# A change to a kernel

A Trainium2 kernel in raw Bass. Each change is traced through the code before it is run; then its result is given, and at the end why.

## The inputs

From the reference program:

~~~python
kernel_name = 'mk_cond_seq_d1_seqx_r4_61c717'
~~~

The reference program's inputs, by name, type and shape:

~~~text
x: float32 [128, 64, 256]
cond_2048: float32 [128, 512]
mask_BxSx1_fk1: float32 [128, 64, 1]
L0_cond_ln_w: float32 [256]
L0_cond_ln_b: float32 [256]
L0_cond_Wq: float32 [256, 256]
L0_cond_bq: float32 [256]
L0_cond_Wk: float32 [256, 256]
L0_cond_bk: float32 [256]
L0_cond_Wv: float32 [256, 256]
L0_cond_bv: float32 [256]
L0_cond_W_emb: float32 [512, 512]
L0_cond_b_emb: float32 [512]
L0_cond_ln2_w: float32 [256]
L0_cond_ln2_b: float32 [256]
L0_cond_W_out: float32 [256, 256]
L0_cond_b_out: float32 [256]
~~~

## The kernel

This version passes the check below. Parts that the changes do not touch are left out, as marked.

~~~python
import numpy as np
import concourse.bass as bass
from concourse import mybir
from contextlib import ExitStack
def build_layer(nc, x, x_t, cond_t, columns_in, b_qvk, mask_rows, wq, wk, wv, w_emb, w_out, b_out, out):
    fp32 = mybir.dt.float32
    f32r = mybir.dt.float32r
    ALU = mybir.AluOpType
    ACT = mybir.ActivationFunctionType
    AX = mybir.AxisListType
    P = 128
    ROWS, D = x.shape
    BATCH, SEQ = mask_rows.shape
    HEADS = 8
    DH = D // HEADS
    C = D // P
    HC = HEADS // C
    GT = 512
    G = ROWS // GT
    T = GT // P
    GB = GT // SEQ
    E = cond_t.shape[0]
    EC = E // P
    AW = DH + 1
    EPS = 1e-5
    ctx = ExitStack()
    with ctx:
        def sb(name, shape, dt=fp32):
            return ctx.enter_context(nc.sbuf_tensor(name, shape, dt))
        def sem(name):
            return ctx.enter_context(nc.semaphore(name))
# ... lines 32 to 34 left out
        w_k_hi = sb("w_k_hi", [P, C, D], f32r)
        w_k_lo = sb("w_k_lo", [P, C, D], f32r)
        w_o_hi = sb("w_o_hi", [P, C, D], f32r)
        w_o_lo = sb("w_o_lo", [P, C, D], f32r)
        bo_all = sb("bo_all", [P, D])
        ident = sb("ident", [P, P])
        mod_scale = sb("mod_scale", [P, C, BATCH])
        mod_shift = sb("mod_shift", [P, C, BATCH])
        off = sb("off", [P, 2, GT])
        neg_half = sb("neg_half", [P, T])
        small = sb("small", [P, 6 * C + ROWS // P])
        lnw, lnb, ln2w, ln2b = (small[:, n * C:n * C + C] for n in range(4))
        b_e = small[:, 4 * C:6 * C]
        mask_c = small[:, 6 * C:]
        emb = sb("emb", [P, 2 * C, BATCH])
        brow = sb("brow", [1, 3 * D])
        fold = sb("fold", [P, C, P])
        inv_row = sb("inv_row", [1, P])
        xstat = sb("xstat", [P, T, 6])
        xmv = sb("xmv", [P, T, 2])
        xr = sb("xr", [P, 8, T])
        xr_rows = sb("xr_rows", [P, 32])
        xhat = sb("xhat", [P, T, D])
        xt_raw = sb("xt_raw", [P, 2, C, GT])
        rows = sb("rows", [P, 2, GT])
        rows_dram = nc.dram_tensor("rows_dram", (2, 2, GT), fp32).ap()
        xt_hi = sb("xt_hi", [P, C, GT], f32r)
        xt_lo = sb("xt_lo", [P, C, GT], f32r)
        kmax = sb("kmax", [P, C, GB])
        k_t = sb("k_t", [P, 2, C, GT])
        qmax = sb("qmax", [P, T, HEADS])
        q_s = sb("q_s", [P, 2, T, D])
        v_s = sb("v_s", [P, 2, T, HEADS, AW])
        e_k = sb("e_k", [P, T, D])
        kv = sb("kv", [P, GB, C, AW])
        rk = sb("rk", [P, 2, GB // 2, C])
        q_t = sb("q_t", [P, C, GT])
        rq = sb("rq", [P, T * C, HC])
        y_s = sb("y_s", [P, T, D])
        ystat = sb("ystat", [P, T, 6])
        ymv = sb("ymv", [P, T, 2])
        yr = sb("yr", [P, 4, T])
        z_s = sb("z_s", [P, C, GT])
        th = sb("th", [P, C, GT])
        th_of = [th[:, 0, :], th[:, 1, :]]
        h_s = sb("h_s", [P, C, GT])
        h_hi = sb("h_hi", [P, C, GT], f32r)
        h_lo = sb("h_lo", [P, C, GT], f32r)
        z_t = q_s[:, 0, :, :].rearrange("p (c t) d -> p c (t d)", c=C)
        th_t = k_t[:, 0, :, :]
# ... lines 85 to 90 left out
        w_e = [z_s, h_s]
        cond = th[:, 0, :].rearrange("p (c b) -> p c b", c=EC)
        tanh_c = th[:, 1, :].rearrange("p (c b) -> p c b", c=EC)
        def bank_pair(name):
            return ctx.enter_context(nc.psum_tensor(name, [P, 2, 512], fp32))
        by = ctx.enter_context(nc.psum_tensor("by", [P, HC, 512], fp32))
        be = [by[:, 0, :], by[:, 1, :]]
        bt = [by[:, 2, :], by[:, 3, :]]
        bk = bank_pair("bk")
        bv = bank_pair("bv")
        bk_ = [bk[:, 0, :], bk[:, 1, :]]
        bv_ = [bv[:, 0, :], bv[:, 1, :]]
        bqv = bv_ + bk_
        small_in = sem("small_in")
        brow_in = sem("brow_in")
        off_in = [sem("off_in0"), sem("off_in1")]
        wk_in = sem("wk_in")
        wqv_in = sem("wqv_in")
        wo_in = sem("wo_in")
        bo_in = sem("bo_in")
        cond_in = sem("cond_in")
        we_in = sem("we_in")
        off_d = sem("off_d")
        kadd_d = sem("kadd_d")
        x_in = [sem("x_in0"), sem("x_in1")]
        xt_in = [sem("xt_in0"), sem("xt_in1")]
        xrow_d = sem("xrow_d")
        rows_out = sem("rows_out")
        rows_in = sem("rows_in")
        xm_d = sem("xm_d")
        xs_d = sem("xs_d")
        x_first = [sem("x_first0"), sem("x_first1")]
        stored = sem("stored")
        pool_init = sem("pool_init")
        id_zero = sem("id_zero")
        fold_ready = sem("fold_ready")
        beta_done = sem("beta_done")
        tanh_c_ready = sem("tanh_c_ready")
        silu_c_ready = sem("silu_c_ready")
        emb_done = sem("emb_done")
        emb_out = sem("emb_out")
        setup_v = sem("setup_v")
        weights_ready = sem("weights_ready")
        wqv_scaled = sem("wqv_scaled")
        wqv_high = sem("wqv_high")
        mod_ready = sem("mod_ready")
        xstat_d = sem("xstat_d")
        xmv_d = sem("xmv_d")
        xr_d = sem("xr_d")
        xhat_d = sem("xhat_d")
        xt_d = sem("xt_d")
        hi_d = sem("hi_d")
        lo_d = sem("lo_d")
# ... lines 144 to 188 left out
        def wait(eng, s, n):
            if isinstance(n, int) and n <= 0:
                return
            eng.wait_ge(s, n)
        def wait_apart(eng, s, n):
            wait(eng, s, n)
            if not isinstance(n, int):
                eng.nop(nofuse=True)
        def steps(eng, body, tail, after_first=None):
            def at(i):
                body(i, i % 2, i + 1 < G, 0 <= i < G, 0 <= i - 1 < G, 0 <= i - 2 < G, i + 3 < G)
# ... lines 200 to 210 left out
        def last_turn(i):
            return isinstance(i, int) and i == G - 1
        L, M = G - 1, G - 2
        def half(s):
            return slice(s * GT // 2, s * GT // 2 + GT // 2)
        def yt_bank(g):
            return bk_ if isinstance(g, int) and g == M else bv_
        def by_batch(ap):
            return ap.rearrange("p c (b s) -> p c b s", s=SEQ)
        def mod_half(mod, s):
            b = L * GB + s * GB // 2
            return mod[:, :, b:b + GB // 2].unsqueeze(3).broadcast_to([P, C, GB // 2, SEQ])
        def shift(eng, g, c):
            z = z_s[:, c, :].rearrange("p (b s) -> p b s", s=SEQ)
            return eng.tensor_tensor(z, z, mod_shift[:, c, span(g, GB)].unsqueeze(2).broadcast_to([P, GB, SEQ]),
                                     ALU.add)
        def first(i):
            return isinstance(i, int) and i == 0
        xt_h = x_t.rearrange("(c p) n -> p c n", p=P)
        x_h = x.rearrange("(g t p) d -> g p t d", t=T, p=P)
        o_h = out.rearrange("(g t p) d -> g p t d", t=T, p=P)
        mask_g = mask_rows.rearrange("(g b) s -> g (b s)", b=GB)
        def group_of(tensor, g):
            return tensor[:, g:g + 1, :] if isinstance(g, int) else tensor[:, bass.ds(g, 1), :]
        def span(g, n):
            return slice(g * n, g * n + n) if isinstance(g, int) else bass.ds(g * n, n)
        @block.sync
        def _(sp):
            def load_x(g, parity):
                sp.dma_start(group_of(x_all, g).rearrange("p g (t d) -> p (g t) d", t=T),
                             x_h[span(g, 1)].rearrange("g p t d -> p (g t) d")).then_inc(x_in[parity], 16)
            def load_xt(g, parity):
                sp.dma_start(xt_raw[:, parity, :, :], xt_h[:, :, span(g, GT)]).then_inc(xt_in[parity], 16)
            def rows_stored(g, parity):
                wait(sp, xrow_d, g - 1)
                wait(sp, rows_in, 16 * g - 48)
                for n in range(4):
                    sp.dma_start(rows_dram[parity].rearrange("k (t p) -> (k t) p", p=P)[:, 32 * n:32 * n + 32],
                                 xr_rows[32 * n:32 * n + 2 * T, :]).then_inc(rows_out, 16)
            def rows_loaded(g, parity):
                wait(sp, rows_out, 64 * g - 64)
                wait(sp, xs_d, 2 * g - 4)
                sp.dma_start(rows[:, :, :].rearrange("p k n -> p (k n)").unsqueeze(1),
                             rows_dram[parity:parity + 1].rearrange("o k n -> o (k n)").unsqueeze(0)
                             .broadcast_to([P, 1, 2 * GT])).then_inc(rows_in, 16)
            def load_off(g, parity):
                sp.dma_start(off[:, parity, :].unsqueeze(1),
                             mask_g[span(g, 1)].unsqueeze(0).broadcast_to([P, 1, GT])).then_inc(off_in[parity], 16)
            for n in range(2):
                sp.dma_start(x_all[:, 0, 2 * n * D:2 * n * D + 2 * D].rearrange("p (t d) -> p t d", d=D),
                             x_h[0][:, 2 * n:2 * n + 2, :]).then_inc(x_first[n], 16)
            sp.dma_start(w_qv[:, :, 0:D], wq.rearrange("(c p) n -> p c n", p=P)).then_inc(wqv_in, 16)
            sp.dma_start(w_qv[:, :, D:2 * D], wv.rearrange("(c p) n -> p c n", p=P)).then_inc(wqv_in, 16)
            load_off(0, 0)
            load_x(1, 1)
            for n in range(2):
                sp.dma_start(w_e[n][:, :, :], w_emb[n * 2 * P:(n + 1) * 2 * P, :]
                             .rearrange("(c p) n -> p c n", p=P)).then_inc(we_in, 16)
            load_x(2, 0)
            sp.dma_start(w_o, w_out.rearrange("(c p) n -> p c n", p=P)).then_inc(wo_in, 16)
            sp.dma_start(bo_all[:, :], b_out[None, :].broadcast_to([P, D])).then_inc(bo_in, 16)
            load_off(1, 1)
            load_xt(2, 0)
            def store(g):
                wait(sp, res_d, 2 * g + 2)
                sp.dma_start(o_h[span(g, 1)].rearrange("g p t d -> p (g t) d"),
                             group_of(x_all, g).rearrange("p g (t d) -> p (g t) d", t=T)).then_inc(stored, 16)
            def body(i, par, N, F, B, O, S):
                if isinstance(i, int) and i < 0:
                    return
                if S:
                    wait(sp, xstat_d, 4 * i + 5)
                    load_x(i + 3, 1 - par)
                if N and not first(i):
                    wait(sp, kadd_d, 2 * i)
                    load_off(i + 1, 1 - par)
                if not (isinstance(i, int) and i + 2 >= G):
                    rows_stored(i + 2, par)
                if O and not (isinstance(i, int) and i < 3):
                    store(i - 3)
                if not (isinstance(i, int) and i + 2 >= G):
                    if not first(i):
                        if not (isinstance(i, int) and i < 2):
                            wait(sp, lo_d, 2 * i + 2)
                        load_xt(i + 2, par)
                    rows_loaded(i + 2, par)
            def store_half(s):
                sp.wait_ge(res_t[s], 1)
                sp.dma_start(o_h[L][:, 2 * s:2 * s + 2, :],
                             x_all[:, L, 2 * s * D:(2 * s + 2) * D].rearrange("p (t d) -> p t d", d=D)
                             ).then_inc(stored, 16)
            def tail():
                store(L - 2)
                store_half(0)
                store(M)
                store_half(1)
            steps(sp, body, tail)
            sp.wait_ge(stored, 16 * (G + 1))
        @block.gpsimd
        def _(pool):
            pool.memset(ident[:, :], 0.0).then_inc(id_zero, 1)
            pool.memset(neg_half[:, :], -0.5).then_inc(pool_init, 1)
            pool.wait_ge(id_zero, 1)
            pool.affine_select(out=ident[:, :], in_=ident[:, :], compare_op=ALU.not_equal, fill=1.0, base=0,
                               pattern=[[-1, P]], channel_multiplier=1).then_inc(pool_init, 1)
            pool.memset(inv_row[:, :], 1.0 / D).then_inc(pool_init, 1)
            pool.memset(v_s[:, :, :, :, DH:AW], 1.0).then_inc(pool_init, 1)
            pool.memset(xr[:, :, :], 0.0).then_inc(pool_init, 1)
            def k_shifted(c):
                pool.wait_ge(kmax_d, c + 1)
                kk = k_t[:, 0, c, :].rearrange("p (b s) -> p b s", s=SEQ)
                nc.gpsimd.tensor_tensor(kk, kk, kmax[:, c, :].unsqueeze(2).broadcast_to([P, GB, SEQ]),
                                        ALU.subtract).then_inc(ksub_d, 1)
            def shifts(g):
                for c in range(C):
                    wait(pool, zs_d, 2 * g + c + 1)
                    shift(nc.gpsimd, g, c).then_inc(z_d, 1)
            def h_low(g, c):
                wait(pool, hhi_d, 2 * g + c + 1)
                wait(pool, o_d, 2 * g)
                nc.gpsimd.tensor_tensor(h_lo[:, c, :], h_s[:, c, :], h_hi[:, c, :].bitcast(fp32),
                                        ALU.subtract).then_inc(hlo_d, 1)
            def x_scaled(g, parity, c):
                if c == 0:
                    wait(pool, rows_in, 16 * g - 16)
                    wait(pool, xt_in[parity], 8 * (g - parity))
                xc = xt_raw[:, parity, c, :]
                nc.gpsimd.tensor_tensor(xc, xc, rows[:, 0, :], ALU.mult).then_inc(xm_d, 1)
                wait(pool, xm_d, 2 * g + c - 3)
                nc.gpsimd.tensor_tensor(xc, xc, rows[:, 1, :], ALU.add).then_inc(xs_d, 1)
            def x_rstd(g):
                wait(pool, xhat_d, 4 * g if isinstance(g, int) and g < 3 else 2 * T)
                wait(pool, xrow_d, g - 2)
                wait_apart(pool, xmv_d, 4 * g + 4)
                nc.gpsimd.tensor_scalar(xr[:, 2, :], xmv[:, :, 1], 1.0, EPS, ALU.mult, ALU.add).then_inc(xr_d, 1)
                wait(pool, xr_d, 4 * g + 1)
                nc.gpsimd.tensor_tensor(xr[:, 0, :], xr[:, 2, :], neg_half[:, :], ALU.pow).then_inc(xr_d, 1)
                wait(pool, xr_d, 4 * g + 2)
                nc.gpsimd.tensor_tensor(xr[:, 3, :], xmv[:, :, 0], xr[:, 0, :], ALU.mult).then_inc(xr_d, 1)
                wait_apart(pool, xr_d, 4 * g + 3)
                nc.gpsimd.tensor_scalar(xr[:, 1, :], xr[:, 3, :], -1.0, 1.0, ALU.mult, ALU.add).then_inc(xr_d, 1)
            def y_scale(g):
                wait(pool, yhat_d, 4 * g)
                wait(pool, yve_d, 2 * g + 2)
                nc.gpsimd.tensor_tensor(yr[:, 1, :], yr[:, 0, :], neg_half[:, :], ALU.pow).then_inc(yr_d, 1)
                wait(pool, yr_d, 2 * g + 1)
                nc.gpsimd.tensor_tensor(yr[:, 3, :], yr[:, 2, :], yr[:, 1, :], ALU.mult).then_inc(yr_d, 1)
            def x_biased(g):
                if first(g):
                    pool.wait_ge(bo_in, 16)
                    pool.wait_ge(xhat_d, 4)
                wait(pool, xstat_d, 4 * g + 4)
                xg = group_of(x_all, g).rearrange("p g (t d) -> p (g t) d", t=T)
                nc.gpsimd.tensor_tensor(xg, xg, bo_all[:, :].unsqueeze(1).broadcast_to([P, T, D]),
                                        ALU.add).then_inc(xb_d, 1)
            def body(i, par, N, F, B, O, S):
                if isinstance(i, int) and i < 0:
                    pool.wait_ge(pool_init, 5)
                    pool.wait_ge(xmv_d, T)
                    nc.gpsimd.tensor_scalar(xr[:, 2, :], xmv[:, :, 1], 1.0, EPS, ALU.mult, ALU.add).then_inc(xr_d, 1)
                    pool.wait_ge(xr_d, 1)
                    nc.gpsimd.tensor_tensor(xr[:, 0, :], xr[:, 2, :], neg_half[:, :], ALU.pow).then_inc(xr_d, 1)
                    pool.wait_ge(xr_d, 4)
                    for t in (2, 3):
                        nc.gpsimd.tensor_scalar(xhat[:, t, :], x_all[:, 0, t * D:t * D + D], xr[:, 0, t:t + 1],
                                                xr[:, 1, t:t + 1], ALU.mult, ALU.add).then_inc(xhat_d, 1)
                    x_rstd(1)
                    return
                if O:
                    if isinstance(i, int) and i == 2:
                        pool.wait_ge(mod_ready, C)
                    shifts(i - 2)
                if first(i):
                    k_shifted(0)
                    k_shifted(1)
# ... lines 386 to 388 left out
                for c in range(C):
                    if N and c == 0 and not first(i):
                        x_scaled(i + 1, 1 - par, c)
                    if O:
                        h_low(i - 2, c)
                    if N and c == 1 and not first(i):
                        x_scaled(i + 1, 1 - par, c)
                if B:
                    y_scale(i - 1)
                if last_turn(i):
                    pool.wait_ge(yr_d, 2 * M + 2)
                    for t in range(T):
                        nc.gpsimd.tensor_scalar(y_s[:, t, :], y_s[:, t, :], yr[:, 1, t:t + 1], yr[:, 3, t:t + 1],
                                                ALU.mult, ALU.add).then_inc(yhat_d, 1)
                if S and not first(i):
                    x_rstd(i + 3)
                if not last_turn(i):
                    x_biased(i)
                if first(i):
                    x_rstd(3)
            def y_rstd(s):
                n = slice(2 * s, 2 * s + 2)
                pool.wait_ge(yve_d, 2 * L + 2 * s + 2)
                nc.gpsimd.tensor_tensor(yr[:, 1, n], yr[:, 0, n], neg_half[:, n], ALU.pow).then_inc(yr_d, 1)
                pool.wait_ge(yr_d, 2 * L + 2 * s + 1)
                nc.gpsimd.tensor_tensor(yr[:, 3, n], yr[:, 2, n], yr[:, 1, n], ALU.mult).then_inc(yr_d, 1)
            def tail():
                shifts(M)
                y_rstd(0)
                pool.wait_ge(yr_d, 2 * L + 2)
                nc.gpsimd.tensor_scalar(y_s[:, 1, :], y_s[:, 1, :], yr[:, 1, 1:2], yr[:, 3, 1:2],
                                        ALU.mult, ALU.add).then_inc(yhat_t[0], 1)
                y_rstd(1)
                h_low(M, 0)
                h_low(M, 1)
            steps(pool, body, tail)
        @block.scalar
        def _(act):
            act.dma_start(small[:, :], columns_in).then_inc(small_in, 16)
            act.dma_start(w_k, wk.rearrange("(c p) n -> p c n", p=P)).then_inc(wk_in, 16)
            act.dma_start(brow[:, :], b_qvk[None, :]).then_inc(brow_in, 16)
            act.dma_start(cond[:, :, :], cond_t.rearrange("(c p) b -> p c b", p=P)).then_inc(cond_in, 16)
            act.wait_ge(pool_init, 1)
            nc.scalar.activation(yr[:, 1, :], neg_half[:, :], ACT.Tanh)
            def weights_qv_high():
                for c in range(C):
                    act.wait_ge(wqv_scaled, c + 1)
                    nc.scalar.activation(w_qv_hi[:, c, :], w_qv[:, c, :], ACT.Copy).then_inc(wqv_high, 1)
            def tanh_cond():
                act.wait_ge(cond_in, 16)
                nc.scalar.activation(tanh_c[:, :, :], cond[:, :, :], ACT.Tanh, scale=0.5).then_inc(tanh_c_ready, 1)
            def mask_offset(g, parity):
                wait(act, off_in[parity], 16 * (g // 2 + 1) if isinstance(g, int) else 8 * (g - parity) + 16)
                nc.scalar.activation(off[:, parity, :], off[:, parity, :], ACT.Identity, scale=-1.0,
                                     bias=1.0).then_inc(off_d, 1)
            def v_tile(i, par, t):
                wait(act, qv_d, 4 * i + t + 1)
                if t == 0:
                    wait(act, att_d, i - 1)
                nc.scalar.activation(v_s[:, par, t, :, 0:DH],
                                     bqv[t][:, D:2 * D].rearrange("p (h d) -> p h d", d=DH), ACT.Copy,
                                     scale=mask_c[:, i * T + t:i * T + t + 1] if isinstance(i, int)
                                     else mask_c[:, bass.ds(i * T + t, 1)]).then_inc(v_d, 1)
            def x_high(g, parity, c):
                wait(act, xs_d, 2 * g + c - 3)
                wait(act, qv_d, 4 * g)
                nc.scalar.activation(xt_hi[:, c, :], xt_raw[:, parity, c, :], ACT.Copy).then_inc(hi_d, 1)
            def y_hat_all(g):
                wait(act, yr_d, 2 * g + 2)
                for t in range(T):
                    nc.scalar.activation(y_s[:, t, :], y_s[:, t, :], ACT.Identity, scale=yr[:, 1, t:t + 1],
                                         bias=yr[:, 3, t:t + 1]).then_inc(yhat_d, 1)
            def x_high_turned(g):
                for c in range(C):
                    act.wait_ge(xt_d, 2 * g + c + 1)
                    wait(act, qv_d, 4 * g)
                    nc.scalar.activation(xt_hi[:, c, :], bt[c][:, :], ACT.Copy).then_inc(hi_d, 1)
            def x_hat_one():
                act.wait_ge(xr_d, 8)
                act.wait_ge(xt_d, 2)
                for t in range(T):
                    nc.scalar.activation(xhat[:, t, :], x_all[:, 1, t * D:t * D + D], ACT.Identity,
                                         scale=xr[:, 0, t:t + 1], bias=xr[:, 1, t:t + 1]).then_inc(xhat_d, 1)
            def emb_copied():
                act.wait_ge(emb_done, 1)
                for j in range(2 * C):
                    nc.scalar.activation(emb[:, j, :], be[1][:, j * BATCH:(j + 1) * BATCH], ACT.Identity,
                                         scale=0.5, bias=b_e[:, j:j + 1]).then_inc(emb_out, 1)
            def k_exp_first(c):
                act.wait_ge(ksub_d, c + 1)
                nc.scalar.activation(k_t[:, 0, c, :], k_t[:, 0, c, :], ACT.Exp).then_inc(kexp_d, 1)
            def exp_k_copied(g, e):
                wait(act, ekt_d, 2 * g + e + 1)
                wait(act, att_d, g)
                nc.scalar.activation(e_k[:, 2 * e:2 * e + 2, :].rearrange("p t d -> p (t d)"), be[e][:, :],
                                     ACT.Copy).then_inc(ek_d, 1)
            def q_exp(g, parity, e):
                wait(act, qsub_d, 4 * g + 2 * e + 2)
                q2 = q_s[:, parity, 2 * e:2 * e + 2, :].rearrange("p t d -> p (t d)")
                nc.scalar.activation(q2, q2, ACT.Exp).then_inc(qexp_d, 1)
            def k_exp(g, parity, c):
                wait(act, kmax_d, 2 * g + c + 1)
                for n in range(GB):
                    kk = k_t[:, parity, c, n * SEQ:n * SEQ + SEQ]
                    last = nc.scalar.activation(kk, kk, ACT.Exp, scale=-1.0, bias=kmax[:, c, n:n + 1])
                last.then_inc(kexp_d, 1)
            def q_copied(g):
                wait(act, y_d, g)
                for c in range(C):
                    wait(act, eqt_d, 2 * g + c + 1)
                    nc.scalar.activation(q_t[:, c, :], bt[c][:, :], ACT.Copy).then_inc(qt_d, 1)
            def z_tanh(g, home):
                for c in range(C):
                    wait(act, z_d, 2 * g + c + 1)
                    wait(act, qt_d, 2 * g + c + 3)
                    nc.scalar.activation(home[c], z_s[:, c, :], ACT.Tanh, scale=0.5).then_inc(th_d, 1)
            def h_high(g, c):
                wait(act, h_d, 2 * g + c + 1)
                wait(act, o_d, 2 * g)
                nc.scalar.activation(h_hi[:, c, :], h_s[:, c, :], ACT.Copy).then_inc(hhi_d, 1)
            def body(i, par, N, F, B, O, S):
                if isinstance(i, int) and i < 0:
                    act.wait_ge(xr_d, 4)
                    for t in (0, 1):
# ... lines 513 to 515 left out
                if O:
                    y_hat_all(i - 2)
                if first(i):
                    x_high_turned(0)
                    weights_qv_high()
# ... lines 521 to 535 left out
                if O:
                    h_high(i - 2, 1)
                if first(i):
                    x_hat_one()
                else:
                    k_exp(i, par, 1)
                v_tile(i, par, 2)
                if first(i):
                    k_exp_first(1)
                    emb_copied()
                v_tile(i, par, 3)
                if N:
                    mask_offset(i + 1, 1 - par)
                    if first(i):
                        x_high_turned(1)
                    else:
# ... lines 552 to 554 left out
            def y_hat(t):
                nc.scalar.activation(y_s[:, t, :], y_s[:, t, :], ACT.Identity, scale=yr[:, 1, t:t + 1],
                                     bias=yr[:, 3, t:t + 1]).then_inc(yhat_t[t // 2], 1)
            def half_tanh(s):
                act.wait_ge(z_td, s + 1)
                nc.scalar.activation(th_t[:, :, half(s)], z_t[:, :, half(s)], ACT.Tanh, scale=0.5).then_inc(th_td, 1)
            def half_high(s):
                act.wait_ge(h_td, s + 1)
                nc.scalar.activation(h_hi_t[:, :, half(s)], h_t[:, :, half(s)], ACT.Copy).then_inc(hhi_td, 1)
# ... lines 564 to 583 left out
        def _(dve):
            done = [0]
            def link(ins):
                done[0] += 1
                ins.then_inc(setup_v, 1)
                dve.wait_ge(setup_v, done[0])
            def x_stats(g, parity):
                first = isinstance(g, int)
                if first and g == 0:
                    dve.wait_ge(x_first[0], 16)
                elif first:
                    wait(dve, x_in[parity], 16 * (g // 2 + parity))
                else:
                    wait(dve, x_in[parity], 8 * (g - parity) + 16 * parity)
                wait(dve, xr_d, 4 * g)
                for t in range(T):
                    if first and g == 0 and t == 2:
                        dve.wait_ge(x_first[1], 16)
                    nc.vector.bn_stats(xstat[:, t, :], group_of(x_all, g)[:, :, t * D:t * D + D]
                                       .rearrange("p g n -> p (g n)")).then_inc(xstat_d, 1)
                for t in range(T):
                    wait_apart(dve, xstat_d, 4 * g + t + 1)
                    nc.vector.bn_aggr(xmv[:, t, :], xstat[:, t, :]).then_inc(xmv_d, 1)
            def x_rows(g):
                wait(dve, xr_d, 4 * g + 4)
                wait(dve, rows_out, 64 * g - 128)
                nc.vector.transpose(xr_rows[:, :], xr[:, :, :].rearrange("p a t -> p (a t)")).then_inc(xrow_d, 1)
            def first_xr():
                dve.wait_ge(xr_d, 2)
                nc.vector.tensor_tensor(xr[:, 3, :], xmv[:, :, 0], xr[:, 0, :], ALU.mult).then_inc(xr_d, 1)
                dve.wait_ge(xr_d, 3)
                nc.vector.tensor_scalar(xr[:, 1, :], xr[:, 3, :], -1.0, 1.0, ALU.mult, ALU.add).then_inc(xr_d, 1)
            def fold_rows():
                link(nc.vector.memset(fold[:, :, :], 1.0))
                dve.wait_ge(small_in, 16)
                link(nc.vector.tensor_tensor(lnb, lnb, lnw, ALU.subtract))
                for c in range(C):
                    nc.vector.tensor_scalar(fold[:, c, :], fold[:, c, :], lnb[:, c:c + 1], 1.0 / D,
                                            ALU.mult, ALU.mult).then_inc(fold_ready, 1)
            def split(w, hi, lo):
                link(nc.vector.tensor_copy(hi[:, :, :], w))
                nc.vector.tensor_tensor(lo[:, :, :], w, hi[:, :, :].bitcast(fp32),
                                        ALU.subtract).then_inc(weights_ready, 1)
            def weights_k_scaled():
                dve.wait_ge(wk_in, 16)
                dve.wait_ge(beta_done, 1)
                for c in range(C):
                    last = nc.vector.scalar_tensor_tensor(w_k[:, c, :], w_k[:, c, :], lnw[:, c:c + 1],
                                                          bk_[0][:, 0:D], ALU.mult, ALU.add)
                link(last)
            def weights_k_split():
                split(w_k, w_k_hi, w_k_lo)
            def silu_cond():
                dve.wait_ge(tanh_c_ready, 1)
                nc.vector.scalar_tensor_tensor(tanh_c[:, :, :], tanh_c[:, :, :], 1.0, cond[:, :, :],
                                               ALU.add, ALU.mult).then_inc(silu_c_ready, 1)
            def weights_qv_scaled():
                dve.wait_ge(wqv_in, 32)
                dve.wait_ge(beta_done, 2)
                for c in range(C):
                    nc.vector.scalar_tensor_tensor(w_qv[:, c, :], w_qv[:, c, :], lnw[:, c:c + 1],
                                                   bv_[0][:, :], ALU.mult, ALU.add).then_inc(wqv_scaled, 1)
            def weights_qv_low():
                for c in range(C):
                    dve.wait_ge(wqv_high, c + 1)
                    last = nc.vector.tensor_tensor(w_qv_lo[:, c, :], w_qv[:, c, :], w_qv_hi[:, c, :].bitcast(fp32),
                                                   ALU.subtract)
                last.then_inc(weights_ready, 1)
            def weights_o():
                dve.wait_ge(wo_in, 16)
                link(nc.vector.tensor_scalar(w_o, w_o, 0.5, None, ALU.mult))
                split(w_o, w_o_hi, w_o_lo)
            def modulation():
                dve.wait_ge(emb_out, 2 * C)
                link(nc.vector.tensor_scalar(emb[:, 0:C, :], emb[:, 0:C, :], 1.0, None, ALU.add))
                for c in range(C):
                    nc.vector.tensor_scalar(mod_scale[:, c, :], emb[:, c, :], ln2w[:, c:c + 1], None,
                                            ALU.mult)
                    nc.vector.scalar_tensor_tensor(mod_shift[:, c, :], emb[:, c, :], ln2b[:, c:c + 1],
                                                   emb[:, C + c, :], ALU.mult, ALU.add).then_inc(mod_ready, 1)
            def after_first():
                first_xr()
                weights_k_scaled()
                weights_k_split()
                weights_qv_scaled()
            q_of = [b[:, :, 0:D].rearrange("p t (h d) -> p t h d", d=DH) for b in (bv, bk)]
            def q_max(i, n):
                wait(dve, v_d, 4 * i + 2 * n + 2)
                wait(dve, qsub_d, 4 * i + 2 * n - 2)
                nc.vector.tensor_reduce(out=qmax[:, 2 * n:2 * n + 2, :], in_=q_of[n], axis=AX.X,
                                        op=ALU.max).then_inc(qmax_d, 1)
            def q_shifted(i, par, n):
                if n == 0:
                    wait(dve, eqt_d, 2 * i - 2)
                wait(dve, qmax_d, 2 * i + n + 1)
                nc.vector.tensor_tensor(q_s[:, par, 2 * n:2 * n + 2, :].rearrange("p t (h d) -> p t h d", d=DH), q_of[n],
                                        qmax[:, 2 * n:2 * n + 2, :].unsqueeze(3).broadcast_to([P, 2, HEADS, DH]),
                                        ALU.subtract).then_inc(qsub_d, 2)
            def k_masked(i, par, c):
                wait(dve, k_d, 2 * i + c + 1)
                wait(dve, off_d, i + 1)
                if c == 0:
                    wait(dve, ekt_d, 2 * i - 2)
                sign, op = (-1000000.0, ALU.add) if first(i) else (1000000.0, ALU.subtract)
                nc.vector.scalar_tensor_tensor(k_t[:, par, c, :], off[:, par, :], sign, bk_[c][:, :],
                                               ALU.mult, op).then_inc(kadd_d, 1)
            def k_max(i, par, c):
                wait(dve, kadd_d, 2 * i + c + 1)
                wait(dve, kexp_d, 2 * i + c - 1)
                nc.vector.tensor_reduce(out=kmax[:, c, :],
                                        in_=k_t[:, par, c, :].rearrange("p (b s) -> p b s", s=SEQ),
                                        axis=AX.X, op=ALU.max if first(i) else ALU.min).then_inc(kmax_d, 1)
            def x_low(i, full):
                wait(dve, hi_d, 2 * i + 2)
                nc.vector.tensor_tensor(xt_lo[:, :, :], full, xt_hi[:, :, :].bitcast(fp32),
                                        ALU.subtract).then_inc(lo_d, 2)
            def z_scaled(g):
                for c in range(C):
                    wait(dve, yt_d, 2 * g + c + 1)
                    wait(dve, h_d, 2 * g)
                    nc.vector.tensor_tensor(
                        z_s[:, c, :].rearrange("p (b s) -> p b s", s=SEQ),
                        yt_bank(g)[c][:, :].rearrange("p (b s) -> p b s", s=SEQ),
                        mod_scale[:, c, span(g, GB)].unsqueeze(2).broadcast_to([P, GB, SEQ]),
                        ALU.mult).then_inc(zs_d, 1)
            def kv_scaled(g):
                wait(dve, att_d, g + 1)
                wait(dve, kv_d, 2 * g)
                sums = [be[e][:, 0:GB // 2 * C * AW].rearrange("p (b c n) -> p b c n", c=C, n=AW)
                        for e in range(2)]
                nc.vector.reciprocal(rk[:, :, :, :].rearrange("p e b c -> p e (b c)"),
                                     by[:, 0:2, 0:GB // 2 * C * AW].rearrange("p e (j n) -> p e j n", n=AW)[:, :, :, DH]
                                     ).then_inc(rk_d, 1)
                wait(dve, y_d, g)
                wait(dve, rk_d, g + 1)
                for e in range(2):
                    nc.vector.tensor_tensor(
                        kv[:, e:GB:2, :, :], sums[e],
                        rk[:, e, :, :].unsqueeze(3).broadcast_to([P, GB // 2, C, AW]),
                        ALU.mult).then_inc(kv_d, 1)
            def h_product(g, c, home):
                wait(dve, th_d, 2 * g + c + 1)
                wait(dve, hlo_d, 2 * g)
                nc.vector.scalar_tensor_tensor(h_s[:, c, :], home[c], 1.0, z_s[:, c, :],
                                               ALU.add, ALU.mult).then_inc(h_d, 1)
            y_of = by[:, :, 0:T * C * AW].rearrange("p h (j n) -> p j h n", n=AW)
            TC = T * C // 2
            def y_sums(g):
                wait(dve, yt_d, 2 * g)
                wait(dve, ys_d, 2 * g)
                wait(dve, yr_d, 2 * g)
                wait(dve, y_d, g + 1)
                nc.vector.reciprocal(rq[:, :, :], y_of[:, :, :, DH]).then_inc(rq_d, 1)
                wait(dve, rq_d, g + 1)
            def y_scaled_all(g):
                nc.vector.tensor_tensor(
                    y_s[:, :, :].rearrange("p t (c h d) -> p (t c) h d", c=C, h=HC), y_of[:, :, :, 0:DH],
                    rq[:, :, :].unsqueeze(3).broadcast_to([P, T * C, HC, DH]), ALU.mult).then_inc(ys_d, 2)
            def y_scaled(g, n):
                part = slice(n * TC, n * TC + TC)
                nc.vector.tensor_tensor(
                    y_s[:, 2 * n:2 * n + 2, :].rearrange("p t (c h d) -> p (t c) h d", c=C, h=HC),
                    y_of[:, part, :, 0:DH],
                    rq[:, part, :].unsqueeze(3).broadcast_to([P, TC, HC, DH]),
                    ALU.mult).then_inc(ys_d, 1)
            def y_stats(g, tiles):
                for t in tiles:
                    wait(dve, ys_d, 2 * g + t // 2 + 1)
                    nc.vector.bn_stats(ystat[:, t, :], y_s[:, t, :]).then_inc(ystat_d, 1)
                for t in tiles:
                    wait_apart(dve, ystat_d, 4 * g + t + 1)
                    nc.vector.bn_aggr(ymv[:, t, :], ystat[:, t, :]).then_inc(ymv_d, 1)
                n = slice(tiles[0], tiles[-1] + 1)
                wait(dve, yhat_d, 4 * g)
                wait_apart(dve, ymv_d, 4 * g + tiles[-1] + 1)
                nc.vector.tensor_scalar(yr[:, 0, n], ymv[:, n, 1], 1.0, EPS, ALU.mult, ALU.add).then_inc(yve_d, 1)
                nc.vector.tensor_scalar(yr[:, 2, n], ymv[:, n, 0], -1.0, None, ALU.mult).then_inc(yve_d, 1)
            def residual_all(g):
                wait(dve, xb_d, g + 1)
                wait(dve, o_d, 2 * g + 2)
                xg = group_of(x_all, g).rearrange("p g n -> p (g n)")
                nc.vector.tensor_tensor(xg, bv[:, :, :].rearrange("p e n -> p (e n)"), xg, ALU.add).then_inc(res_d, 2)
            def residual(g, e):
                wait(dve, xb_d, g + 1)
                wait(dve, o_d, 2 * g + e + 1)
                xg = group_of(x_all, g)[:, :, 2 * e * D:2 * e * D + 2 * D].rearrange("p g n -> p (g n)")
                nc.vector.tensor_tensor(xg, bv_[e][:, :], xg, ALU.add).then_inc(res_d, 1)
            def body(i, par, N, F, B, O, S):
                if isinstance(i, int) and i < 0:
                    x_stats(0, 0)
                    return
                if first(i):
                    x_low(0, by[:, 2:4, :])
                    weights_qv_low()
                    x_stats(1, 1)
                k_masked(i, par, 0)
                k_max(i, par, 0)
                if first(i):
                    silu_cond()
                k_masked(i, par, 1)
                if O:
                    z_scaled(i - 2)
                k_max(i, par, 1)
                if first(i):
                    x_stats(2, 0)
                if B:
                    kv_scaled(i - 1)
                if O:
                    h_product(i - 2, 0, bt)
                    h_product(i - 2, 1, bt)
                if isinstance(i, int) and i == 1:
                    modulation()
                if S and not first(i):
                    x_stats(i + 3, 1 - par)
                if not (isinstance(i, int) and i + 2 >= G) and not first(i):
                    x_rows(i + 2)
                q_max(i, 0)
                if B:
                    y_sums(i - 1)
                q_shifted(i, par, 0)
                if B:
                    y_scaled_all(i - 1)
                    y_stats(i - 1, (0, 1, 2, 3))
                if first(i):
                    weights_o()
                    x_rows(2)
                q_max(i, 1)
                q_shifted(i, par, 1)
                if first(i):
                    x_low(1, by[:, 2:4, :])
                    x_stats(3, 1)
                elif N:
                    x_low(i + 1, xt_raw[:, 1 - par, :, :])
                if O and not last_turn(i):
                    residual_all(i - 2)
            def half_z(s):
                dve.wait_ge(yt_t, s + 1)
                nc.vector.tensor_tensor(by_batch(z_t[:, :, half(s)]),
                                        by_batch(be[s][:, :].rearrange("p (c n) -> p c n", c=C)),
                                        mod_half(mod_scale, s), ALU.mult).then_inc(zs_t, 1)
                dve.wait_ge(zs_t, s + 1)
                nc.vector.tensor_tensor(by_batch(z_t[:, :, half(s)]), by_batch(z_t[:, :, half(s)]),
                                        mod_half(mod_shift, s), ALU.add).then_inc(z_td, 1)
            def half_h(s):
                dve.wait_ge(th_td, s + 1)
                nc.vector.scalar_tensor_tensor(h_t[:, :, half(s)], th_t[:, :, half(s)], 1.0, z_t[:, :, half(s)],
                                               ALU.add, ALU.mult).then_inc(h_td, 1)
            def half_low(s):
                dve.wait_ge(hhi_td, s + 1)
                nc.vector.tensor_tensor(h_lo_t[:, :, half(s)], h_t[:, :, half(s)],
                                        h_hi_t[:, :, half(s)].bitcast(fp32), ALU.subtract).then_inc(hlo_td, 1)
            def half_residual(s):
                dve.wait_ge(xb_d, G)
                dve.wait_ge(o_td, s + 1)
                xg = x_all[:, L, 2 * s * D:2 * s * D + 2 * D]
                nc.vector.tensor_tensor(xg, bk_[s][:, :], xg, ALU.add).then_inc(res_t[s], 1)
            def tail():
                kv_scaled(L)
# ... lines 842 to 864 left out
        def _(pe):
            def mm(dst, lhsT, rhs, start, stop):
                return nc.tensor.matmul(dst, lhsT, rhs, start=start, stop=stop)
            def beta(dst, w, b0, n):
                for c in range(C):
                    mm(dst[:, 0:n], fold[:, c, :], w[:, c, :], c == 0, False)
                mm(dst[:, 0:n], inv_row[:, :], brow[:, b0:b0 + n], False, True).then_inc(beta_done, 1)
            def warm(n):
                for _ in range(n):
                    mm(be[0][:, 0:P], ident[:, :], ident[:, :], True, True)
# ... lines 875 to 877 left out
            pe.wait_ge(brow_in, 16)
            pe.wait_ge(wk_in, 16)
            beta(bk_[0], w_k, 2 * D, D)
            pe.wait_ge(wqv_in, 32)
            beta(bv_[0], w_qv, 0, 2 * D)
            def emb_products():
                pe.wait_ge(silu_c_ready, 1)
                pe.wait_ge(we_in, 32)
                for j in range(2 * C):
                    for c in range(EC):
                        last = mm(be[1][:, j * BATCH:(j + 1) * BATCH], w_e[c // 2][:, c % 2, j * P:(j + 1) * P],
                                  tanh_c[:, c, :], c == 0, c == EC - 1)
                last.then_inc(emb_done, 1)
# ... lines 891 to 903 left out
            def exp_k_transposed(g, par):
                if isinstance(g, int) and g == 0:
                    pe.wait_ge(emb_out, 2 * C)
                    pe.wait_ge(pool_init, 4)
                wait(pe, kexp_d, 2 * g + 2)
                for e in range(2):
                    wait(pe, ys_d, 2 * (g - 1) + 2)
                    for t in (2 * e, 2 * e + 1):
                        for c in range(C):
                            last = nc.tensor.transpose(be[e][:, (t % 2) * D + c * P:(t % 2) * D + c * P + P],
                                                       k_t[:, 1 - par, c, t * P:t * P + P], ident[:, :])
                    last.then_inc(ekt_d, 1)
            def y_transposed(g):
                wait(pe, yhat_d, 4 * g + 4)
                for c in range(C):
                    if isinstance(g, int) and g == M:
                        pe.wait_ge(qsub_d, 4 * L + c + 3)
                    else:
                        wait(pe, res_d, 2 * (g - 1) + c + 1)
                    for t in range(T):
                        last = nc.tensor.transpose(yt_bank(g)[c][:, t * P:t * P + P], y_s[:, t, c * P:c * P + P],
                                                   ident[:, :])
                    last.then_inc(yt_d, 1)
            def q_transposed(g, parity):
                wait(pe, qexp_d, 2 * g + 2)
                for c in range(C):
                    wait(pe, ys_d, 2 * g)
                    for t in range(T):
                        last = nc.tensor.transpose(bt[c][:, t * P:t * P + P], q_s[:, parity, t, c * P:c * P + P],
                                                   ident[:, :])
                    last.then_inc(eqt_d, 1)
            def attention(g, parity):
                wait(pe, ek_d, 2 * g + 2)
                wait_apart(pe, v_d, 4 * g + 4)
                for t in range(T):
                    for c in range(C):
                        col = (t * C + c) * AW
                        for h in range(HC):
                            ch = c * P + h * DH
                            for e in range(2):
                                rows = slice(e * SEQ, e * SEQ + SEQ)
                                last = mm(be[e][h * DH:h * DH + DH, col:col + AW], e_k[rows, t, ch:ch + DH],
                                          v_s[rows, parity, t, c * HC + h, :], True, True)
                last.then_inc(att_d, 1)
            def y_product(g):
                wait(pe, kv_d, 2 * g + 2)
                wait(pe, qt_d, 2 * g + 2)
                for t in range(T):
                    for c in range(C):
                        col = (t * C + c) * AW
                        for e in range(2):
                            b = 2 * t + e
                            for h in range(HC):
                                rows = slice(h * DH, h * DH + DH)
                                last = mm(by[e * SEQ:e * SEQ + SEQ, h, col:col + AW],
                                          q_t[rows, c, b * SEQ:b * SEQ + SEQ], kv[rows, b, c, :], True, True)
                last.then_inc(y_d, 1)
            def out_tiles(bank, hi, lo, e, low_ready):
                for t in (2 * e, 2 * e + 1):
                    tok = slice(t * P, t * P + P)
                    dst = bank[:, (t % 2) * D:(t % 2) * D + D]
                    for c in range(C):
                        mm(dst, hi[:, c, tok], w_o_hi[:, c, :], c == 0, False)
                        mm(dst, hi[:, c, tok], w_o_lo[:, c, :], False, False)
                    if low_ready and t % 2 == 0:
                        low_ready()
                    for c in range(C):
                        last = mm(dst, lo[:, c, tok], w_o_hi[:, c, :], False, c == C - 1)
                return last
            def out_product(g, e):
                if e == 0:
                    wait(pe, hhi_d, 2 * g + 2)
                out_tiles(bv_[e], h_hi, h_lo, e, (lambda: wait(pe, hlo_d, 2 * g + 2)) if e == 0 else None
                          ).then_inc(o_d, 1)
            def x_transposed(g):
                pe.wait_ge(xhat_d, 4 * g + 4)
                for c in range(C):
                    for t in range(T):
                        last = nc.tensor.transpose(bt[c][:, t * P:t * P + P], xhat[:, t, c * P:c * P + P], ident[:, :])
                    last.then_inc(xt_d, 1)
            def k_high(i, c):
                out_c = slice(c * P, c * P + P)
                wait_apart(pe, qsub_d, 4 * i + c - 1)
                for j in range(C):
                    wait(pe, hi_d, 2 * i + j + 1)
                    mm(bk_[c][:, :], w_k_hi[:, j, out_c], xt_hi[:, j, :], j == 0, False)
                    mm(bk_[c][:, :], w_k_lo[:, j, out_c], xt_hi[:, j, :], False, False)
            def k_low(i, c):
                out_c = slice(c * P, c * P + P)
                wait(pe, lo_d, 2 * i + 2)
                for j in range(C):
                    last = mm(bk_[c][:, :], w_k_hi[:, j, out_c], xt_lo[:, j, :], False, j == C - 1)
                last.then_inc(k_d, 1)
# ... lines 997 to 1040 left out
            def half_y_transposed(s):
                pe.wait_ge(yhat_t[s], 2)
                pe.wait_ge(ys_d, 2 * G)
                for c in range(C):
                    for t in range(2):
                        last = nc.tensor.transpose(be[s][:, c * 2 * P + t * P:c * 2 * P + t * P + P],
                                                   y_s[:, 2 * s + t, c * P:c * P + P], ident[:, :])
                last.then_inc(yt_t, 1)
            def half_out(s):
                pe.wait_ge(hhi_td, s + 1)
                out_tiles(bk_[s], h_hi_t, h_lo_t, s, lambda: pe.wait_ge(hlo_td, s + 1)).then_inc(o_td, 1)
# ... lines 1052 to 1073 left out
_ARGS = ["x", "x_t", "cond_t", "columns_in", "b_qvk", "mask_rows", "wq", "wk", "wv", "w_emb", "w_out", "b_out"]
def kernel(x, cond_2048, mask_BxSx1_fk1, L0_cond_ln_w, L0_cond_ln_b, L0_cond_Wq, L0_cond_bq, L0_cond_Wk, L0_cond_bk,
# ... lines 1076 to 1080 left out
    P = 128
    def columns(v):
        return np.ascontiguousarray(np.asarray(v).reshape(-1, P).T)
# ... lines 1084 to 1091 left out
    for name, a in zip(_ARGS, arrays):
        a = np.ascontiguousarray(a)
        feed[f"in_{name}"] = a
        args.append(nc.dram_tensor(f"in_{name}", a.shape, mybir.dt.from_np(a.dtype), kind="ExternalInput").ap())
    out = nc.dram_tensor("out_0", (b * s, d), mybir.dt.float32, kind="ExternalOutput").ap()
# ... lines 1097 to 1100 left out
~~~

## The check

Each version is built for the chip and then run in the instruction-level simulator with its race detector on. The run must end, and the outputs must be finite and agree with the reference within bounds. A version can fail by a data race, a semaphore race, a deadlock, NaN or inf, wrong values, a read of memory that it has not written, or a refusal by the build. The simulator fills memory that was never written with NaN and refuses most reads of bytes that still belong to an earlier tile.

## Change 1, to the kernel above

~~~diff
--- before.py
+++ after.py
@@ -56,7 +56,7 @@
         xr_rows = sb("xr_rows", [P, 32])
         xhat = sb("xhat", [P, T, D])
         xt_raw = sb("xt_raw", [P, 2, C, GT])
-        rows = sb("rows", [P, 2, GT])
+        rows = sb("rows", [P, 2, 2, GT])
         rows_dram = nc.dram_tensor("rows_dram", (2, 2, GT), fp32).ap()
         xt_hi = sb("xt_hi", [P, C, GT], f32r)
         xt_lo = sb("xt_lo", [P, C, GT], f32r)
@@ -116,7 +116,7 @@
         xt_in = [sem("xt_in0"), sem("xt_in1")]
         xrow_d = sem("xrow_d")
         rows_out = sem("rows_out")
-        rows_in = sem("rows_in")
+        rows_in = [sem("rows_in0"), sem("rows_in1")]
         xm_d = sem("xm_d")
         xs_d = sem("xs_d")
         x_first = [sem("x_first0"), sem("x_first1")]
@@ -243,16 +243,16 @@
                 sp.dma_start(xt_raw[:, parity, :, :], xt_h[:, :, span(g, GT)]).then_inc(xt_in[parity], 16)
             def rows_stored(g, parity):
                 wait(sp, xrow_d, g - 1)
-                wait(sp, rows_in, 16 * g - 48)
+                wait(sp, rows_in[parity], 8 * (g - parity) - 16)
                 for n in range(4):
                     sp.dma_start(rows_dram[parity].rearrange("k (t p) -> (k t) p", p=P)[:, 32 * n:32 * n + 32],
                                  xr_rows[32 * n:32 * n + 2 * T, :]).then_inc(rows_out, 16)
             def rows_loaded(g, parity):
                 wait(sp, rows_out, 64 * g - 64)
-                wait(sp, xs_d, 2 * g - 4)
-                sp.dma_start(rows[:, :, :].rearrange("p k n -> p (k n)").unsqueeze(1),
+                wait(sp, xs_d, 2 * g - 6)
+                sp.dma_start(rows[:, parity, :, :].rearrange("p k n -> p (k n)").unsqueeze(1),
                              rows_dram[parity:parity + 1].rearrange("o k n -> o (k n)").unsqueeze(0)
-                             .broadcast_to([P, 1, 2 * GT])).then_inc(rows_in, 16)
+                             .broadcast_to([P, 1, 2 * GT])).then_inc(rows_in[parity], 16)
             def load_off(g, parity):
                 sp.dma_start(off[:, parity, :].unsqueeze(1),
                              mask_g[span(g, 1)].unsqueeze(0).broadcast_to([P, 1, GT])).then_inc(off_in[parity], 16)
@@ -261,8 +261,10 @@
                              x_h[0][:, 2 * n:2 * n + 2, :]).then_inc(x_first[n], 16)
             sp.dma_start(w_qv[:, :, 0:D], wq.rearrange("(c p) n -> p c n", p=P)).then_inc(wqv_in, 16)
             sp.dma_start(w_qv[:, :, D:2 * D], wv.rearrange("(c p) n -> p c n", p=P)).then_inc(wqv_in, 16)
+            sp.wait_ge(wk_in, 16)
             load_off(0, 0)
             load_x(1, 1)
+            sp.dma_start(cond[:, :, :], cond_t.rearrange("(c p) b -> p c b", p=P)).then_inc(cond_in, 16)
             for n in range(2):
                 sp.dma_start(w_e[n][:, :, :], w_emb[n * 2 * P:(n + 1) * 2 * P, :]
                              .rearrange("(c p) n -> p c n", p=P)).then_inc(we_in, 16)
@@ -332,12 +334,12 @@
                                         ALU.subtract).then_inc(hlo_d, 1)
             def x_scaled(g, parity, c):
                 if c == 0:
-                    wait(pool, rows_in, 16 * g - 16)
+                    wait(pool, rows_in[parity], 8 * (g - parity))
                     wait(pool, xt_in[parity], 8 * (g - parity))
                 xc = xt_raw[:, parity, c, :]
-                nc.gpsimd.tensor_tensor(xc, xc, rows[:, 0, :], ALU.mult).then_inc(xm_d, 1)
+                nc.gpsimd.tensor_tensor(xc, xc, rows[:, parity, 0, :], ALU.mult).then_inc(xm_d, 1)
                 wait(pool, xm_d, 2 * g + c - 3)
-                nc.gpsimd.tensor_tensor(xc, xc, rows[:, 1, :], ALU.add).then_inc(xs_d, 1)
+                nc.gpsimd.tensor_tensor(xc, xc, rows[:, parity, 1, :], ALU.add).then_inc(xs_d, 1)
             def x_rstd(g):
                 wait(pool, xhat_d, 4 * g if isinstance(g, int) and g < 3 else 2 * T)
                 wait(pool, xrow_d, g - 2)
@@ -427,7 +429,6 @@
             act.dma_start(small[:, :], columns_in).then_inc(small_in, 16)
             act.dma_start(w_k, wk.rearrange("(c p) n -> p c n", p=P)).then_inc(wk_in, 16)
             act.dma_start(brow[:, :], b_qvk[None, :]).then_inc(brow_in, 16)
-            act.dma_start(cond[:, :, :], cond_t.rearrange("(c p) b -> p c b", p=P)).then_inc(cond_in, 16)
             act.wait_ge(pool_init, 1)
             nc.scalar.activation(yr[:, 1, :], neg_half[:, :], ACT.Tanh)
             def weights_qv_high():
@@ -786,17 +787,15 @@
                 k_max(i, par, 1)
                 if first(i):
                     x_stats(2, 0)
+                elif not (isinstance(i, int) and i + 2 >= G):
+                    x_rows(i + 2)
                 if B:
                     kv_scaled(i - 1)
                 if O:
                     h_product(i - 2, 0, bt)
                     h_product(i - 2, 1, bt)
-                if isinstance(i, int) and i == 1:
-                    modulation()
                 if S and not first(i):
                     x_stats(i + 3, 1 - par)
-                if not (isinstance(i, int) and i + 2 >= G) and not first(i):
-                    x_rows(i + 2)
                 q_max(i, 0)
                 if B:
                     y_sums(i - 1)
@@ -811,6 +810,7 @@
                 q_shifted(i, par, 1)
                 if first(i):
                     x_low(1, by[:, 2:4, :])
+                    modulation()
                     x_stats(3, 1)
                 elif N:
                     x_low(i + 1, xt_raw[:, 1 - par, :, :])
~~~

### Trace

1. The diff, hunk by hunk.
- `rows` grows from `[P, 2, GT]` to `[P, 2, 2, GT]`, 4 KiB more per partition.
- `rows_in` becomes two semaphores, one per parity.
- `rows_stored` waits on `rows_in[parity]`. `rows_loaded` waits `xs_d` at 2g-6 instead of 2g-4 and writes `rows[:, parity]`.
- SP gains `sp.wait_ge(wk_in, 16)` and the `cond` load.
- `x_scaled` waits on `rows_in[parity]` and reads `rows[:, parity, ...]`.
- ACT loses the `cond` load.
- DVE calls `x_rows(i + 2)` earlier in the body. `modulation()` moves from body 1 to the end of body 0, before `x_stats(3, 1)`.

2. Space. `bqv[t][:, D:2 * D]` in a 512-column bank gives D=256, C=2, DH=32, AW=33. `cond` fills 512 columns with EC=4, so BATCH=128; SEQ=64 gives ROWS=8192 and G=16. If `x_all` holds every group it takes 64 KiB, and the three `w_qv` forms take 12. The other tensors, counting 2 KiB each for `w_k` and `w_o`, bring the sum to about 190 KiB with the new 4. Some declarations are left out. The Trainium skill's SBUF page gives about 208 KiB usable, so the estimate is not near the limit.

3. Do the new counts name the right load? Loads start at g=2. `rows_in[0]` reaches 16 at g=2 and 32 at g=4; `rows_in[1]` reaches 16 at g=3 and 32 at g=5.
- `x_scaled` waits 8*(g-parity): g=2 gives 16, g=3 gives 16, g=4 gives 32, g=15 gives 112. Loads 3, 5, ..., 15 are seven, and 7*16=112. Exact.
- `rows_stored` waits 8*(g-parity)-16: g=2 and 3 give 0 and are skipped, g=4 gives 16 (load 2), g=5 gives 16 (load 3), g=15 gives 96 (load 13). The overwritten DRAM slot `rows_dram[parity]` was last read by load g-2, so this is the needed wait.

4. Is the SBUF half overwritten while it is being read? The two `x_scaled` calls of a group add 2 to `xs_d`. After group g-2 the count is 2*(g-3)=2g-6. Load 4 waits for 2, which is both adds of group 2; load 15 waits for 24, groups 2 to 13. Each awaited add also comes after a wait on its multiply: for g=2, c=0 the `xm_d` wait is 1, for c=1 it is 2. The last reader of that half is therefore finished. The wait closes the reuse.

5. Can two loads share one semaphore while a wait on it is open? The Trainium skill's DMA page warns that two in-flight DMAs on one semaphore can fill a partial count. Load g+2 is issued only once `rows_in[parity]` has reached the count of load g and `xs_d` has reached 2g-2, by which time Pool has passed its wait for g. Loads g and g+1 may now overlap, but on different semaphores. No mixing.

6. Did the old, stricter `xs_d` wait protect something else on SP? With SP one group further ahead, the other writes are:
- `load_off(i + 1, ...)` waits `kadd_d` 2i, so both `k_masked` of group i-1 have read that half.
- `load_xt(i + 2, par)` waits `lo_d` 2i+2 from i=2. At i=1 it touches `xt_raw[1]` for the first time, since `x_low(1)` reads `by`.
- `load_x(i + 3, ...)` waits `xstat_d` 4i+5, past the `x_in` wait of group i+1.
- The `rows_out` total is waited in full, 64g-64, before SP goes on to the next stores.
Each has its own guard.

7. The setup loads. Can `sp.wait_ge(wk_in, 16)` hang? ACT issues `w_k` as its second instruction with no wait before it. SP then issues `off`, `x`, `cond` and `w_e`. `tanh_cond` still waits `cond_in` 16, and `silu_cond` waits `tanh_c_ready`, behind it. `cond` occupies `th[:, 0, :]`. The printed later writer, `z_tanh`, can reach `th` only through `th_of`, and even its first call, for group 0's z, comes only after `z_scaled(0)` in DVE body 2. `silu_cond`, the last reader of `cond`, ran on DVE in body 0. The order survives the change of queue.

8. Does the earlier `x_rows(i + 2)` deadlock? It waits `xr_d` 4i+12 and `rows_out` 64i.
- i=1: `xr_d` 16 comes from Pool's `x_rstd(3)` at the end of body 0. That needs `xmv_d` 16 (DVE body 0), `xrow_d` 1 (`x_rows(2)`, body 0) and `xhat_d` 8 (ACT `x_hat_one`). `rows_out` 64 is the four stores of group 2 in SP body 0.
- Middle, i=6: `xr_d` 36 comes from `x_rstd(8)` in Pool body 5, after `h_low(3, ...)` and `y_scale(4)`. The `yve_d` is from DVE body 5. `h_high(3, 1)` stands before `v_tile(5, par, 2)` on ACT, and DVE's `q_max(5, 1)` already required `v_d` 24, hence those tiles. Nothing in this chain needs `kv_scaled(5)` or `h_product(4)`, now behind the call. `rows_out` 384 needs `rows_stored(7)` in SP body 5, which needs `xrow_d` 6, given by `x_rows(7)` in DVE body 5.
- Last, i=13: `x_rows(15)` waits `xr_d` 64, from `x_rstd(15)` in Pool body 12. Bodies 14 and 15 make no call, as before.
No cycle appears.

9. Do `xr` and `xr_rows` stay ordered? `x_rstd(i + 3)` waits `xrow_d` i+1, which is exactly `x_rows(i + 2)` done. The transpose waits for all four `xr_d` steps of its group and for the stores of the previous group before it overwrites `xr_rows`. `x_stats(i + 3)` writes only `xstat` and `xmv`, and waits `xr_d` 4i+12 itself. The swapped order is free of conflict.

10. `modulation()` in body 0. It waits `emb_out` 4. Could ACT be blocked behind DVE? ACT runs `emb_copied()` before `v_tile(i, par, 3)` and `x_high_turned(1)`; DVE has already passed `q_max(0, 1)` (`v_d` 4) and `x_low(1, ...)` (`hi_d` 4), both later on ACT. The wait is met without DVE's help. PE's `emb_products` needs `silu_c_ready`, given earlier in DVE body 0, and `we_in` 32, which SP issues unconditionally after `wk_in`.

11. `link` counts in emission order. `weights_o()` emits its links before `modulation()` in body 0, and execution follows the same order, so `done[0]` matches. The `+1` on `emb` is waited on before its readers. `ln2w` and `ln2b` come from `small`, waited in `fold_rows`. Pool waits `mod_ready` C at i=2, and `z_scaled(0)` is in DVE body 2. Between them DVE waits on its own later increments, such as `xstat_d` 13 in `x_stats(3, 1)`, and the in-order queue places the modulation writes ahead. The Trainium skill warns of stale reads from immediately preceding DVE results, but here whole bodies and waits lie between.

12. Left out in part: `body`, `kernel`, `steps`, `tail`; `qv_tile` is left out whole. The printed parity arguments are already used for `xt_raw` and `off`, and the new register wait has the same form as `8 * (g - parity) + 16`.

13. The riskiest access is the load into `rows[:, parity]` with its relaxed wait. It is closed by `wait(sp, xs_d, 2 * g - 6)` together with `wait(pool, rows_in[parity], 8 * (g - parity))`. The moved transpose and modulation have their producers behind them on every engine. No fault was found in the printed lines; the forecast is a pass.

Verdict before the run: it passes the check (chance of passing: 90 in 100).

### Result

The version passed the check.

## Why change 1 passed

A near version failed with a semaphore race:

~~~text
SemaphoreRace: SP (I-87) increments semaphore 118:rows_in from 16 to 32 and is not ordered after Pool (I-346)'s wait for it >= 16, which can be met by SP (I-75) (incremented it to 16) and also by this update: on hardware the wait may pass after either.
~~~

From that version to this one:

~~~diff
--- before.py
+++ after.py
@@ -117,5 +117,5 @@
         xrow_d = sem("xrow_d")
         rows_out = sem("rows_out")
-        rows_in = sem("rows_in")
+        rows_in = [sem("rows_in0"), sem("rows_in1")]
         xm_d = sem("xm_d")
         xs_d = sem("xs_d")
@@ -244,5 +244,5 @@
             def rows_stored(g, parity):
                 wait(sp, xrow_d, g - 1)
-                wait(sp, rows_in, 16 * g - 48)
+                wait(sp, rows_in[parity], 8 * (g - parity) - 16)
                 for n in range(4):
                     sp.dma_start(rows_dram[parity].rearrange("k (t p) -> (k t) p", p=P)[:, 32 * n:32 * n + 32],
@@ -253,5 +253,5 @@
                 sp.dma_start(rows[:, parity, :, :].rearrange("p k n -> p (k n)").unsqueeze(1),
                              rows_dram[parity:parity + 1].rearrange("o k n -> o (k n)").unsqueeze(0)
-                             .broadcast_to([P, 1, 2 * GT])).then_inc(rows_in, 16)
+                             .broadcast_to([P, 1, 2 * GT])).then_inc(rows_in[parity], 16)
             def load_off(g, parity):
                 sp.dma_start(off[:, parity, :].unsqueeze(1),
@@ -335,5 +335,5 @@
             def x_scaled(g, parity, c):
                 if c == 0:
-                    wait(pool, rows_in, 16 * g - 16)
+                    wait(pool, rows_in[parity], 8 * (g - parity))
                     wait(pool, xt_in[parity], 8 * (g - parity))
                 xc = xt_raw[:, parity, c, :]
~~~

The easiest place to break was the relaxed wait `wait(sp, xs_d, 2 * g - 6)`. For load 3 it is 0 and is skipped, so loads 2 and 3 can be in flight together.

The near version already had two halves of `rows` but one `rows_in`. Pool's wait for group 2, `16 * g - 16` = 16, was meant for load 2. The message says SP (I-87), raising `rows_in` from 16 to 32, is not ordered after Pool (I-346)'s wait for 16. By the counts these are loads 3 and 2, since only `rows_loaded` raises `rows_in` and the first load is load 2.

Before the change, `2 * g - 4` made load 3 wait for `xs_d` 2, both adds of group 2, which Pool issues after that wait.

Now loads 2 and 3 use different semaphores. The next load on the same one is load g+2. It follows `rows_stored`, which waits `rows_in[parity]` to 8*(g-parity), and `xs_d` 2g-2, which Pool reaches only past its wait for g. That same `xs_d` wait protects the SBUF half.

The rule comes from the message: an increment that can also meet a wait must be ordered after that wait, or after the increments that the wait counted. The DMA page of the Trainium skill gives the hardware reason: two DMAs in flight on one semaphore can fill the count before the first has landed.

The trace in hindsight. Step 5 decided it: loads g and g+1 may overlap "but on different semaphores", and load g+2 is held back until Pool has passed its wait for g. Steps 3 and 4 supply the counts, which recount correctly: 16, 16, 32 and 112 for the Pool waits, 24 for load 15's `xs_d`. Step 2 rests partly on unprinted declarations and step 12 on unprinted calls. The pass settles, for the simulator, the doubts over space, the moved `x_rows` and `modulation()`, and the `cond` load on SP; no chip run is shown.

To carry over. When a buffer fed by DMA is doubled and its reuse wait relaxed by one group, check whether two loads can now be outstanding on one semaphore; if so, a wait for the first count can be met by the second load. Recount each per-parity wait, and find what holds load g+2 behind the consumer's wait for load g, or behind the increments of load g.
